# A change to a kernel

A Trainium2 kernel in Tile for eight cores. Each change is traced through the code before it is run; then its result is given, and at the end why.

## The kernel

This version passes the check below.

~~~python
import contextlib
import numpy as np
import concourse.bass as bass
import concourse.tile as tile
from concourse import mybir
from concourse.libnrt import PhysicalAddress, get_dma_mask_from_physical, logical_to_physical_core_id
F32 = mybir.dt.float32
F16 = mybir.dt.float16
BF = mybir.dt.bfloat16
U32 = mybir.dt.uint32
AF = mybir.ActivationFunctionType
OP = mybir.AluOpType
AX = mybir.AxisListType
EPS = 1e-5
POOL_K = (6, 9, 12)
NEG = -60000.0
def input_shard_spec():
    return {"L0_attn_X": (None, ("core_a", "core_b", "hbm"), None)}
def route(arm, rank):
    phys = logical_to_physical_core_id(arm.logical - arm.logical % 8 + rank, arm.node_id_4)
    pa = PhysicalAddress.from_phys(phys, node_id=arm.node_id_4)
    return dict(pid=pa.pnc, routing_id=pa.rid, dma_engine_mask=get_dma_mask_from_physical(int(arm) % 128, phys))
def arrivals(arm, rank):
    phys = logical_to_physical_core_id(arm.logical - arm.logical % 8 + rank, arm.node_id_4)
    return get_dma_mask_from_physical(phys, int(arm) % 128).bit_count()
def kernel(tc, ins, outs):
    nc = tc.nc
    out = outs[0]
    V, S, G, PE, SP = nc.vector, nc.scalar, nc.gpsimd, nc.tensor, nc.sync
    flag_np = np.ones((8, 128), np.float32)
    flag_np[0] = 0.0
    flag_d = nc.inline_tensor(flag_np, name="flagc")
    c16 = np.zeros((128, 268), np.float16)
    c16[:, 0:128] = np.eye(128)
    c16[:, 128:136] = np.arange(8)[None]
    for j in range(2):
        for h in range(4):
            for n in range(10):
                c16[64 * j + 10 * h + n, 136 + h] = 1.0
                c16[n, 140 + 64 * j + 10 * h + n] = 1.0
    c16_d = nc.inline_tensor(c16, name="c16c")
    with (
        tc.sbuf_pool(name="const", bufs=1) as cp,
        tc.sbuf_pool(name="work", bufs=2) as wp,
        tc.psum_pool(name="ps", bufs=1) as pp,
        contextlib.ExitStack() as stack,
    ):
        stack.enter_context(tc.manual_schedule())
        def psA(shape, dt=F32):
            return pp.tile(shape, dt, name="psA", tag="a", bufs=4)
        def psB(shape, dt=F32):
            return pp.tile(shape, dt, name="psB", tag="b", bufs=2)
        def psC(shape, dt=F32):
            return pp.tile(shape, dt, name="psC", tag="c", bufs=1)
        psF = pp.tile([128, 512], F32, name="psF", tag="f", bufs=1)
        zer = cp.tile([128, 512], BF, name="zer")
        V.memset(zer[:], 0.0)
        def fill(n):
            for _ in range(n):
                PE.matmul(psF[:], lhsT=zer[:, 0:128], rhs=zer[:], start=True, stop=True)
        xin = cp.tile([128, 2, 128], BF, name="xin")
        wg = cp.tile([128, 8, 256], BF, name="wg")
        wu = cp.tile([128, 8, 256], BF, name="wu")
        wo = cp.tile([128, 8, 2, 128], BF, name="wo")
        Wg, Wu, Wo = ins["L0_ffn_W_gate"], ins["L0_ffn_W_up"], ins["L0_ffn_W_out"]
        cst = cp.tile([128, 268], F16, name="cst")
        ident = cst[:, 0:128]
        iota = cst[:, 128:136]
        raw1 = cp.tile([16, 256], BF, name="raw1")
        raw2 = cp.tile([10, 128], BF, name="raw2")
        wr = cp.tile([128, 8], BF, name="wr")
        bout = cp.tile([8, 128], BF, name="bout")
        bpr = cp.tile([1, 128], BF, name="bpr")
        bnd = cp.tile([10, 128], BF, name="bnd")
        wrp = cp.tile([128, 4, 64], BF, name="wrp")
        flag = cp.tile([128, 1], F32, name="flag")
        wq = cp.tile([128, 1024], BF, name="wq")
        wk = cp.tile([128, 1024], BF, name="wk")
        wv = cp.tile([128, 1024], BF, name="wv")
        wp_ = cp.tile([128, 8, 128], BF, name="wproj")
        S.dma_start(out=cst[:], in_=c16_d[:, :])
        SP.dma_start(out=xin[:], in_=ins["L0_attn_X"][0, :, :].rearrange("(b p) d -> p b d", p=128))
        S.preload_act_table_set("silu_and_others")
        S.dma_start(out=wg[:, 0:4, :], in_=Wg[0:4, :, :].rearrange("e d m -> d e m"))
        S.dma_start(out=wu[:, 0:4, :], in_=Wu[0:4, :, :].rearrange("e d m -> d e m"))
        G.dma_start(out=raw1[0:8, :], in_=ins["L0_ffn_b_gate"][:, :])
        G.dma_start(out=raw1[8:16, :], in_=ins["L0_ffn_b_up"][:, :])
        G.dma_start(out=wr[:], in_=ins["L0_ffn_W_router"][:, :])
        SP.dma_start(out=wg[:, 4:8, :], in_=Wg[4:8, :, :].rearrange("e d m -> d e m"))
        SP.dma_start(out=wu[:, 4:8, :], in_=Wu[4:8, :, :].rearrange("e d m -> d e m"))
        SP.dma_start(out=wo[:], in_=Wo[:, :, :].rearrange("e (p c) d -> p e c d", c=2))
        G.dma_start(out=bout[:], in_=ins["L0_ffn_b_out"][:, :])
        G.dma_start(out=raw2[0:8, :], in_=ins["L0_attn_bq"][:].rearrange("(c m) -> c m", m=128))
        G.memset(wrp[:], 0.0)
        epst = cp.tile([128, 1], F32, name="epst")
        mh = cp.tile([128, 3], F32, name="mh")
        V.memset(epst[:], EPS)
        V.memset(mh[:], -0.5)
        ident32 = cp.tile([128, 128], F32, name="ident32")
        V.tensor_copy(out=ident32[:], in_=ident)
        identb = cp.tile([16, 16], BF, name="identb")
        V.tensor_copy(out=identb[:], in_=ident[0:16, 0:16])
        ones = cp.tile([1, 128], BF, name="ones")
        V.memset(ones[:], 1.0)
        every = cp.tile([128, 8, 256], BF, name="every")
        xTh = cp.tile([128, 128], F16, name="xTh")
        Vx = cp.tile([128, 3, 16, 65], F16, name="Vx")
        V.memset(Vx[:, 1:3, :, 64:65], 1.0)
        NG = 4
        HG = 4
        ROW = 256 * HG
        RB = 128 * ROW
        E = [cp.tile([128, 2, 256, HG], F16, name=f"E{g}") for g in range(NG)]
        negt = cp.tile([128, 512], F16, name="negt")
        dsk = [nc.dram_tensor(f"dsk{g}", [2 * RB], F16) for g in range(NG)]
        bias = cp.tile([128, 2, 16], F32, name="bias")
        bq8 = cp.tile([128, 10], F32, name="bq8")
        brr = cp.tile([128, 2], F32, name="brr")
        wr32 = cp.tile([128, 8], F32, name="wr32")
        BD = cp.tile([128, 128, 4], BF, name="BD")
        def early_consts():
            ps = psC([128, 2, 16], BF)
            for c in range(2):
                PE.transpose(ps[:, c, :], raw1[:, c::2], identb[:])
            V.tensor_copy(out=bias[:], in_=ps[:])
        def late_loads():
            SP.dma_start(out=wrp[:, :, 0:40], in_=ins["L0_attn_Wr"][:, :].rearrange("e (g f) -> e g f", g=4))
            SP.dma_start(out=wk[:], in_=ins["L0_attn_Wk"][:, :])
            SP.dma_start(out=wq[:], in_=ins["L0_attn_Wq"][:, :])
            SP.dma_start(out=wv[:], in_=ins["L0_attn_Wv"][:, :])
            pid = SP.partition_id()
            SP.dma_start(out=flag[:], in_=flag_d[bass.ds(pid, 1), :].rearrange("r p -> (r p)").unsqueeze(1))
            SP.dma_start(out=wp_[:], in_=ins["L0_attn_Wproj"][:, :].rearrange("(c p) d -> p c d", p=128))
            G.memset(negt[:], NEG)
            G.dma_start(out=bnd[:], in_=ins["L0_attn_b_nd"][:, :])
            G.dma_start(out=raw3[:].rearrange("r (g f) -> r g f", g=2)[:, :, 0:40],
                        in_=ins["L0_attn_br"][:].rearrange("(r g f) -> r g f", r=2, g=2))
            G.dma_start(out=bpr[:], in_=ins["L0_attn_bproj"][:].unsqueeze(0))
            G.memset(every[:], 0.0)
            for g in range(NG):
                G.memset(E[g][:, :, 0, :], NEG)
                SP.dma_start(out=bass.AP(dsk[g], 512, [[ROW, 128], [RB, 2], [1, 512]]),
                             in_=negt[:].unsqueeze(1).to_broadcast([128, 2, 512]))
        raw3 = cp.tile([2, 128], BF, name="raw3")
        V.memset(raw3[:], 0.0)
        bndx = cp.tile([128, 128], F16, name="bndx")
        def late_consts():
            ps = psC([128, 10], BF)
            PE.transpose(ps[:, 0:8], raw2[0:8, :], identb[0:8, 0:8])
            PE.transpose(ps[:, 8:10], raw3[:], identb[0:2, 0:2])
            V.tensor_scalar(out=bq8[:, 0:8], in0=ps[:, 0:8], scalar1=0.125, scalar2=None, op0=OP.mult)
            V.tensor_copy(out=brr[:], in_=ps[:, 8:10])
            ps = psC([128, 128])
            PE.matmul(ps[:], lhsT=cst[0:10, 140:268], rhs=bnd[:], start=True, stop=True)
            S.activation(out=bndx[:], in_=ps[:], func=AF.Copy)
        def late_bd():
            for h in range(4):
                G.tensor_scalar(out=BD[:, :, h], in0=bndx[:, ::-1], scalar1=hm32[:, h:h + 1], scalar2=None, op0=OP.mult)
        hm32 = cp.tile([128, 4], F32, name="hm32")
        V.tensor_copy(out=hm32[:], in_=cst[:, 136:140])
        def ln_stats(xa, b, mv, nm):
            st = wp.tile([128, 6], F32, name="st" + nm, bufs=3)
            V.bn_stats(out=st[:], in_=xa[b])
            V.bn_aggr(out=mv[:, b, :], in_=st[:])
        def ln_rstd(mv, rs, b0, nb):
            V.tensor_scalar(out=rs[:, b0:b0 + nb], in0=mv[:, b0:b0 + nb, 1], scalar1=EPS, scalar2=None, op0=OP.add)
            G.tensor_tensor(out=rs[:, b0:b0 + nb], in0=rs[:, b0:b0 + nb], in1=mh[:, 0:nb], op=OP.pow)
        def ln_norm(xa, b, mv, rs, dst):
            V.tensor_scalar(out=dst, in0=xa[b], scalar1=mv[:, b, 0:1], scalar2=rs[:, b:b + 1],
                            op0=OP.subtract, op1=OP.mult)
        def router_mm(xT32, nb):
            pl = psC([128, nb, 8])
            for b in range(nb):
                PE.matmul(pl[:, b, :], lhsT=xT32[:, b, :], rhs=wr32[:], start=(b == 0), stop=(b == nb - 1))
            return pl
        def router_steps(pl, nb, nm, W, scale=1.0):
            lg = wp.tile([128, nb, 8], F32, name="lg" + nm)
            m8 = wp.tile([128, nb, 8], F32, name="m8" + nm)
            ix = wp.tile([128, nb, 8], U32, name="ix" + nm)
            df = wp.tile([128, nb, 9], F32, name="df" + nm)
            den = wp.tile([128, nb, 9], F32, name="den" + nm)
            ex = wp.tile([128, nb, 9], F32, name="ex" + nm)
            sm = wp.tile([128, nb, 1], F32, name="sm" + nm)
            w2 = wp.tile([128, nb, 2], F32, name="w2" + nm)
            ixf = wp.tile([128, nb, 2], F32, name="ixf" + nm)
            w = wp.tile([128, nb, 8], F32, name="w" + nm)
            wt = wp.tile([128, nb, 8], F32, name="wt" + nm)
            wh = wp.tile([128, nb, 8], F16, name="wh" + nm)
            def s0():
                V.tensor_copy(out=lg[:], in_=pl[:])
                for b in range(nb):
                    V.max(out=m8[:, b, :], in_=lg[:, b, :])
                for b in range(nb):
                    V.max_index(out=ix[:, b, :], in_max=m8[:, b, :], in_values=lg[:, b, :])
                G.tensor_tensor(out=df[:, :, 0:8], in0=lg[:], in1=m8[:, :, 0:1].to_broadcast([128, nb, 8]),
                                op=OP.subtract)
                G.tensor_tensor(out=df[:, :, 8:9], in0=m8[:, :, 1:2], in1=m8[:, :, 0:1], op=OP.subtract)
            def s1():
                S.activation(out=df[:], in_=df[:], func=AF.Tanh, scale=0.5)
                G.tensor_scalar(out=den[:], in0=df[:], scalar1=-1.0, scalar2=1.0, op0=OP.mult, op1=OP.add)
                G.tensor_scalar(out=ex[:], in0=df[:], scalar1=1.0, scalar2=None, op0=OP.add)
            def s2():
                V.reciprocal(out=den[:], in_=den[:])
                G.tensor_tensor(out=ex[:], in0=ex[:], in1=den[:], op=OP.mult)
                G.tensor_copy(out=ixf[:], in_=ix[:, :, 0:2])
            def s3():
                V.reduce_sum(out=sm[:], in_=ex[:, :, 0:8], axis=AX.X)
                G.tensor_scalar(out=sm[:], in0=sm[:], scalar1=1e-8, scalar2=1.0, op0=OP.mult, op1=OP.add)
                G.tensor_tensor(out=sm[:], in0=sm[:], in1=ex[:, :, 8:9], op=OP.add)
                for i, m in ((0, w), (1, wt)):
                    for b in range(nb):
                        G.tensor_scalar(out=m[:, b, :], in0=iota, scalar1=ixf[:, b, i:i + 1], scalar2=None,
                                        op0=OP.is_equal)
            def s4():
                V.reciprocal(out=w2[:, :, 0:1], in_=sm[:])
                if scale != 1.0:
                    V.tensor_scalar(out=w2[:, :, 0:1], in0=w2[:, :, 0:1], scalar1=scale, scalar2=None, op0=OP.mult)
                G.tensor_tensor(out=w2[:, :, 1:2], in0=ex[:, :, 8:9], in1=w2[:, :, 0:1], op=OP.mult)
                for i, m in ((0, w), (1, wt)):
                    G.tensor_tensor(out=m[:], in0=m[:], in1=w2[:, :, i:i + 1].to_broadcast([128, nb, 8]), op=OP.mult)
                G.tensor_tensor(out=w[:], in0=w[:], in1=wt[:], op=OP.add)
                G.tensor_copy(out=wh[:], in_=w[:])
            W["w"], W["wh"] = w, wh
            return [s0, s1, s2, s3, s4]
        def ffn_b(xa, nm, mv, rs, hook0):
            nb = 2
            xh = wp.tile([128, nb, 128], F32, name="xh" + nm, bufs=1)
            xT = cp.tile([128, nb, 128], F16, name="xT" + nm)
            xT32 = cp.tile([128, nb, 128], F32, name="xT32" + nm)
            pt = psA([128, 256])
            for b in range(nb):
                ln_norm(xa, b, mv, rs, xh[:, b, :])
                PE.transpose(pt[:, b * 128:b * 128 + 128], xh[:, b, :], ident32[:])
            V.tensor_copy(out=xT[:].rearrange("p b t -> p (b t)"), in_=pt[:])
            S.activation(out=xT32[:].rearrange("p b t -> p (b t)"), in_=pt[:], func=AF.Copy)
            hook0()
            ys = wp.tile([128, nb, 8, 128], F16, name="ys" + nm, bufs=1)
            hT = wp.tile([128, 16, 256], F16, name="hT" + nm, bufs=1)
            xTf = xT[:].rearrange("p b t -> p (b t)")
            W = {}
            def gu_mm(k):
                e, c = divmod(k, 2)
                pg = psA([128, 2, 256])
                PE.matmul(pg[:, 0, :], lhsT=wg[:, e, c::2], rhs=xTf, start=True, stop=False)
                PE.matmul(pg[:, 1, :], lhsT=wu[:, e, c::2], rhs=xTf, start=False, stop=True)
                return pg
            def gu_act(k, pg):
                e, c = divmod(k, 2)
                sl = wp.tile([128, 256], F16, name="sl" + nm, bufs=4)
                S.activation(out=sl[:], in_=pg[:, 0, :], func=AF.Silu, bias=bias[:, c, e:e + 1], scale=1.0)
                if k in POOL_K:
                    up = wp.tile([128, 256], F16, name="up" + nm, bufs=2)
                    S.activation(out=up[:], in_=pg[:, 1, :], func=AF.Identity, bias=bias[:, c, 8 + e:9 + e])
                    G.tensor_tensor(out=hT[:, k, :], in0=up[:], in1=sl[:], op=OP.mult)
                    return
                V.scalar_tensor_tensor(out=hT[:, k, :], in0=pg[:, 1, :], scalar=bias[:, c, 8 + e:9 + e], in1=sl[:],
                                       op0=OP.add, op1=OP.mult)
            def y_mm(b, half):
                py = psB([128, 4, 128])
                for e in range(4):
                    for c in range(2):
                        k = 2 * (4 * half + e) + c
                        PE.matmul(py[:, e, :], lhsT=hT[:, k, b * 128:b * 128 + 128], rhs=wo[:, 4 * half + e, c, :],
                                  start=(e == 0 and c == 0), stop=(c == 1 and e == 3))
                return py
            def y_act(b, half, py, es):
                for e in es:
                    S.activation(out=ys[:, b, 4 * half + e, :], in_=py[:, e, :], func=AF.Copy,
                                 scale=W["w"][:, b, 4 * half + e:4 * half + e + 1])
            def y_dve(b, half, py, e0):
                V.tensor_tensor(out=ys[:, b, 4 * half + e0:4 * half + 4, :], in0=py[:, e0:4, :],
                                in1=W["w"][:, b, 4 * half + e0:4 * half + 4].unsqueeze(2)
                                .to_broadcast([128, 4 - e0, 128]), op=OP.mult)
            def fin_a(b):
                pz = psA([128, 128])
                PE.matmul(pz[:], lhsT=W["wT"][:, b, :], rhs=bout[:], start=True, stop=False)
                for e in range(4):
                    PE.matmul(pz[:], lhsT=ident, rhs=ys[:, b, e, :], start=False, stop=False)
                return pz
            def fin_b(b, pz):
                for e in range(4, 8):
                    PE.matmul(pz[:], lhsT=ident, rhs=ys[:, b, e, :], start=False, stop=(e == 7))
            steps = []
            q = [gu_mm(0), gu_mm(1), gu_mm(2)]
            py = {}
            for k in range(16):
                if k + 3 < 16:
                    q.append(gu_mm(k + 3))
                if k == 0:
                    steps = router_steps(router_mm(xT32, nb), nb, nm, W)
                gu_act(k, q.pop(0))
                if 1 <= k <= 5:
                    steps[k - 1]()
                if k == 8:
                    py[1] = y_mm(1, 0)
                if k == 10:
                    py[0] = y_mm(0, 0)
                if k == 11:
                    y_dve(1, 0, py[1], 0)
                    pw = psC([8, nb, 128], F16)
                    for b in range(nb):
                        PE.transpose(pw[:, b, :], W["wh"][:, b, :], ident)
                if k == 13:
                    wT = wp.tile([8, nb, 128], F16, name="wT" + nm)
                    S.activation(out=wT[:], in_=pw[:], func=AF.Copy)
                    W["wT"] = wT
                    y_dve(0, 0, py[0], 2)
            y_act(0, 0, py[0], (0, 1))
            p1 = fin_a(1)
            py1 = y_mm(1, 1)
            p0 = fin_a(0)
            py0 = y_mm(0, 1)
            for b, p in ((1, py1), (0, py0)):
                y_act(b, 1, p, (0, 1))
                y_dve(b, 1, p, 2)
            fin_b(1, p1)
            fin_b(0, p0)
            return p0, p1
        def ffn_a(xa, nm, mv, rs, hook0, mid):
            nb = 2
            xh = wp.tile([128, nb, 128], F32, name="xh" + nm, bufs=1)
            xT = cp.tile([128, nb, 128], F16, name="xT" + nm)
            xL = cp.tile([128, nb, 128], F16, name="xL" + nm)
            xT32 = cp.tile([128, nb, 128], F32, name="xT32" + nm)
            pt = psA([128, 256])
            for b in range(nb):
                ln_norm(xa, b, mv, rs, xh[:, b, :])
                PE.transpose(pt[:, b * 128:b * 128 + 128], xh[:, b, :], ident32[:])
            xTf, xLf, x32f = [t[:].rearrange("p b t -> p (b t)") for t in (xT, xL, xT32)]
            V.tensor_copy(out=xTf, in_=pt[:])
            S.activation(out=x32f, in_=pt[:], func=AF.Copy)
            V.tensor_tensor(out=xLf, in0=x32f, in1=xTf, op=OP.subtract)
            hook0()
            hT = wp.tile([128, 16, 256], F16, name="hT" + nm, bufs=1)
            hL = wp.tile([128, 16, 256], F16, name="hL" + nm, bufs=1)
            W = {}
            def gu_mm(k):
                e, c = divmod(k, 2)
                pg = psA([128, 2, 256])
                for i, x in ((0, xTf), (1, xLf)):
                    PE.matmul(pg[:, 0, :], lhsT=wg[:, e, c::2], rhs=x, start=(i == 0), stop=False)
                    PE.matmul(pg[:, 1, :], lhsT=wu[:, e, c::2], rhs=x, start=False, stop=(i == 1))
                return pg
            def gu_act(k, pg):
                e, c = divmod(k, 2)
                sl = wp.tile([128, 256], F32, name="sl" + nm, bufs=3)
                h32 = wp.tile([128, 256], F32, name="h32" + nm, bufs=3)
                S.activation(out=sl[:], in_=pg[:, 0, :], func=AF.Silu, bias=bias[:, c, e:e + 1], scale=1.0)
                V.scalar_tensor_tensor(out=h32[:], in0=pg[:, 1, :], scalar=bias[:, c, 8 + e:9 + e], in1=sl[:],
                                       op0=OP.add, op1=OP.mult)
                return h32
            def h_split(k, h32):
                S.activation(out=hT[:, k, :], in_=h32[:], func=AF.Copy)
                G.tensor_tensor(out=hL[:, k, :], in0=h32[:], in1=hT[:, k, :], op=OP.subtract)
            def y_mm(b, e0, n, py):
                for e in range(e0, e0 + n):
                    for i, h in ((0, hT), (1, hL)):
                        for c in range(2):
                            PE.matmul(py[:, e - e0, :], lhsT=h[:, 2 * e + c, b * 128:b * 128 + 128],
                                      rhs=wo[:, e, c, :], start=(e == e0 and i + c == 0),
                                      stop=(e == e0 + n - 1 and i + c == 2))
            acc = [None, None]
            def y_acc(b, e, src):
                t = wp.tile([128, 128], F32, name=f"acc{b}" + nm, bufs=2)
                V.scalar_tensor_tensor(out=t[:], in0=src, scalar=W["w"][:, b, e:e + 1],
                                       in1=xa[b] if acc[b] is None else acc[b], op0=OP.mult, op1=OP.add)
                acc[b] = t[:]
            q = [gu_mm(0), gu_mm(1), gu_mm(2)]
            hs = {}
            for k in range(16):
                if k + 3 < 16:
                    q.append(gu_mm(k + 3))
                if k == 0:
                    steps = router_steps(router_mm(xT32, nb), nb, nm, W, 0.5)
                hs[k] = gu_act(k, q.pop(0))
                if k >= 1:
                    h_split(k - 1, hs.pop(k - 1))
                if 1 <= k <= 5:
                    steps[k - 1]()
                if k in (6, 7):
                    mid[k - 6]()
                if k == 9:
                    pw = psC([8, nb, 128], F16)
                    for b in range(nb):
                        PE.transpose(pw[:, b, :], W["wh"][:, b, :], ident)
                    wT = wp.tile([8, nb, 128], F16, name="wT" + nm)
                    S.activation(out=wT[:], in_=pw[:], func=AF.Copy)
                if k == 10:
                    pz = psC([128, nb, 128])
                    for b in range(nb):
                        PE.matmul(pz[:, b, :], lhsT=wT[:, b, :], rhs=bout[:], start=(b == 0), stop=(b == 1))
                    for b in range(nb):
                        t = wp.tile([128, 128], F32, name=f"acc{b}" + nm, bufs=2)
                        V.tensor_tensor(out=t[:], in0=pz[:, b, :], in1=xa[b], op=OP.add)
                        acc[b] = t[:]
                if k >= 7 and k % 2 == 1:
                    e = (k - 7) // 2
                    py = psB([128, nb, 128])
                    for b in range(nb):
                        for i, h in ((0, hT), (1, hL)):
                            for c in range(2):
                                PE.matmul(py[:, b, :], lhsT=h[:, 2 * e + c, b * 128:b * 128 + 128], rhs=wo[:, e, c, :],
                                          start=(b + i + c == 0), stop=(b + i + c == 3))
                    hs["py", e] = py
                if k >= 10 and k % 2 == 0:
                    e = (k - 10) // 2
                    py = hs.pop(("py", e))
                    for b in (1, 0):
                        y_acc(b, e, py[:, b, :])
            h_split(15, hs.pop(15))
            for e in range(5, 8):
                py = psB([128, nb, 128])
                for b in (1, 0):
                    for i, h in ((0, hT), (1, hL)):
                        for c in range(2):
                            PE.matmul(py[:, b, :], lhsT=h[:, 2 * e + c, b * 128:b * 128 + 128], rhs=wo[:, e, c, :],
                                      start=(b == 1 and i + c == 0), stop=(b == 0 and i + c == 2))
                hs["py", e] = py
            for e in range(3, 8):
                py = hs.pop(("py", e))
                for b in (1, 0):
                    y_acc(b, e, py[:, b, :])
            return acc
        fill(14)
        mv1 = wp.tile([128, 2, 2], F32, name="mv1")
        rs1 = wp.tile([128, 2], F32, name="rs1")
        for b in range(2):
            ln_stats([xin[:, 0, :], xin[:, 1, :]], b, mv1, "1")
        ln_rstd(mv1, rs1, 0, 2)
        def hook0():
            early_consts()
            V.tensor_copy(out=wr32[:], in_=wr[:])
            late_loads()
            cc_box.append(stack.enter_context(
                tc.collective(replica_groups=[list(range(8))], shared_outs=[xTh[:], every[:]], sems=2)
            ))
        mva = wp.tile([128, 2, 2], F32, name="mva")
        rsa = wp.tile([128, 2], F32, name="rsa")
        xha = wp.tile([128, 2, 128], F16, name="xha", bufs=1)
        xTa = cp.tile([128, 2, 128], F16, name="xTa")
        cc_box = []
        x1b = ffn_a([xin[:, b, :] for b in range(2)], "1", mv1, rs1, hook0, (late_consts, late_bd))
        cc = cc_box[0]
        S.preload_act_table_set("exp_and_others")
        pta = psC([128, 2, 128], F16)
        def flip(b):
            PE.transpose(pta[:, b, :], xha[:, b, :], ident)
        ln_stats(x1b, 1, mva, "a")
        ln_rstd(mva, rsa, 1, 1)
        ln_norm(x1b, 1, mva, rsa, xha[:, 1, :])
        ln_stats(x1b, 0, mva, "a")
        ln_rstd(mva, rsa, 0, 1)
        fill(5)
        flip(1)
        V.tensor_copy(out=xTa[:, 1, :], in_=pta[:, 1, :])
        for arm in tc.SwitchCoreId([mybir.EngineType.Pool]):
            r = arm.logical % 8
            cc.remote_dma(xTh[:], xTa[:, 1, :], remote_sem=cc.sems[0], **route(arm, (r + 1) % 8))
            cc.wait_inc(cc.sems[0], arrivals(arm, (r + 7) % 8), acquire=[xTh[:]])
        ln_norm(x1b, 0, mva, rsa, xha[:, 0, :])
        fill(3)
        flip(0)
        V.tensor_copy(out=xTa[:, 0, :], in_=pta[:, 0, :])
        xTo = xTa[:].rearrange("p b t -> p (b t)")
        RT = cp.tile([128, 2, 256], F16, name="RT")
        for j in range(2):
            pr = psA([128, 256])
            PE.matmul(pr[:], lhsT=wrp[:, 2 * j:2 * j + 2, :].rearrange("p g f -> p (g f)"), rhs=xTo,
                      start=True, stop=True)
            if j == 0:
                V.tensor_scalar(out=RT[:, j, :], in0=pr[:], scalar1=brr[:, j:j + 1], scalar2=None, op0=OP.add)
            else:
                S.activation(out=RT[:, j, :], in_=pr[:], func=AF.Identity, bias=brr[:, j:j + 1])
        Gs = [cp.tile([128, 2, 512], F16, name=f"Gs{g}") for g in range(NG)]
        QT = cp.tile([128, 8, 256], F16, name="QT")
        KT = cp.tile([128, 8, 256], F16, name="KT")
        KH = cp.tile([128, 8, 128], F16, name="KH")
        def g_part(g):
            j, gg = divmod(g, 2)
            for b in range(2):
                pgx = psB([128, 512]) if b else psA([128, 512])
                PE.matmul(pgx[:], lhsT=RT[64 * gg:64 * gg + 40, j, b * 128:b * 128 + 128],
                          rhs=BD[64 * gg:64 * gg + 40, :, :].rearrange("p d h -> p (d h)"), start=True, stop=True)
                if b == 0:
                    S.activation(out=Gs[g][:, b, :], in_=pgx[:], func=AF.Copy)
                else:
                    V.tensor_copy(out=Gs[g][:, b, :], in_=pgx[:])
            SP.dma_start(out=bass.AP(dsk[g], 0, [[ROW, 128], [RB, 2], [1, 512]]), in_=Gs[g][:])
        def q_part(c):
            pq = psA([128, 2, 256])
            for i in range(2):
                PE.matmul(pq[:, i, :], lhsT=wq[:, (c + i) * 128:(c + i) * 128 + 128], rhs=xTo, start=(i == 0),
                          stop=(i == 1))
            for i in range(2):
                S.activation(out=QT[:, c + i, :], in_=pq[:, i, :], func=AF.Identity, bias=bq8[:, c + i:c + i + 1],
                             scale=0.125)
        def k_part(c):
            pk = psB([128, 2, 256])
            for i in range(2):
                PE.matmul(pk[:, i, :], lhsT=wk[:, (c + i) * 128:(c + i) * 128 + 128], rhs=xTo, start=(i == 0),
                          stop=(i == 1))
            V.tensor_copy(out=KT[:, c:c + 2, :], in_=pk[:])
        def kh_part(c):
            pk = psA([128, 4, 128])
            for i in range(4):
                PE.matmul(pk[:, i, :], lhsT=wk[:, (c + i) * 128:(c + i) * 128 + 128], rhs=xTh[:], start=(i == 0),
                          stop=(i == 3))
            V.tensor_copy(out=KH[:, c:c + 4, :], in_=pk[:])
        def v_part(kb, hh, on_act):
            pv = psB([128, 512])
            xk = xTh[:] if kb == 0 else xTa[:, kb - 1, :]
            PE.matmul(pv[:], lhsT=xk, rhs=wv[:, hh * 512:hh * 512 + 512], start=True, stop=True)
            dst = Vx[:, kb, hh * 8:hh * 8 + 8, 0:64]
            src = pv[:].rearrange("p (h d) -> p h d", h=8)
            if kb == 0:
                S.activation(out=dst, in_=src, func=AF.Copy, scale=flag[:, 0:1])
            elif on_act:
                S.activation(out=dst, in_=src, func=AF.Copy)
            else:
                V.tensor_copy(out=dst, in_=src)
        for g in range(4):
            g_part(g)
        for g in range(4):
            SP.dma_start(out=E[g][:, :, 1:256, :].rearrange("p b j h -> p b (j h)"),
                         in_=bass.AP(dsk[g], 0, [[ROW - HG, 128], [RB, 2], [1, 255 * HG]]))
        G.tensor_copy(out=Vx[:, 0, :, 64:65], in_=flag[:, 0:1].unsqueeze(1).to_broadcast([128, 16, 1]))
        q_part(0)
        k_part(0)
        q_part(2)
        k_part(2)
        kh_part(0)
        v_part(1, 0, True)
        v_part(2, 0, False)
        v_part(0, 0, True)
        q_part(4)
        k_part(4)
        q_part(6)
        k_part(6)
        fill(4)
        An = cp.tile([128, 2, 16, 64], F16, name="An")
        AT = cp.tile([128, 8, 256], F16, name="AT")
        PIECES = [(0, 0), (1, 0), (1, 1), (2, 1)]
        WT = {}
        def logits(c):
            pls = []
            for s in range(2):
                pl = psA([128, 512])
                r = slice(64 * s, 64 * s + 64)
                for kb, q0, nq, col in ((1, 0, 256, 128), (2, 128, 128, 384), (0, 0, 128, 0)):
                    kt = KH[r, c, :] if kb == 0 else KT[r, c, (kb - 1) * 128:kb * 128]
                    PE.matmul(pl[:, col:col + nq], lhsT=kt, rhs=QT[r, c, q0:q0 + nq], start=(kb == 1), stop=False)
                pls.append(pl)
            for s in range(2):
                h = 2 * c + s
                g, hl = divmod(h, HG)
                pl = pls[s]
                for i, (kb, q) in enumerate(PIECES):
                    off = 128 * (kb - q)
                    PE.matmul(pl[:, i * 128:i * 128 + 128], lhsT=E[g][:, q, off:off + 128, hl], rhs=ident,
                              start=False, stop=(i == 3))
                wt = wp.tile([128, 512], BF, name="wt", bufs=6)
                S.activation(out=wt[:], in_=pl[:], func=AF.Exp)
                WT[h] = wt
        def av(c):
            pa = psB([128, 2, 2, 65])
            for s in range(2):
                h = 2 * c + s
                for q in range(2):
                    for i2 in range(2):
                        i = 2 * q + i2
                        kb = PIECES[i][0]
                        PE.matmul(pa[:, q, s, :], lhsT=WT[h][:, i * 128:i * 128 + 128], rhs=Vx[:, kb, h, :],
                                  start=(s == 0 and i == 0), stop=(s == 1 and i == 3))
            rc = wp.tile([128, 2, 2, 1], F32, name="rc")
            V.reciprocal(out=rc[:], in_=pa[:, :, :, 64:65])
            V.tensor_tensor(out=An[:, :, 2 * c:2 * c + 2, :], in0=pa[:, :, :, 0:64],
                            in1=rc[:].to_broadcast([128, 2, 2, 64]), op=OP.mult)
        def at(c):
            pt = psC([128, 256], F16)
            for q in range(2):
                PE.transpose(pt[:, q * 128:q * 128 + 128], An[:, q, 2 * c:2 * c + 2, :].rearrange("p h d -> p (h d)"),
                             ident)
            V.tensor_copy(out=AT[:, c, :], in_=pt[:])
        rest = [lambda: kh_part(4), lambda: v_part(2, 1, False), lambda: v_part(1, 1, False), lambda: v_part(0, 1, True)]
        for c in range(8):
            logits(c)
            if c < 4:
                rest[c]()
            if c >= 1:
                av(c - 1)
            if c >= 2:
                at(c - 2)
        S.preload_act_table_set("silu_and_others")
        av(7)
        at(6)
        x2 = cp.tile([128, 2, 128], F32, name="x2")
        mv2 = wp.tile([128, 2, 2], F32, name="mv2")
        rs2 = wp.tile([128, 2], F32, name="rs2")
        pos = []
        perm = ident32[:].rearrange("p (a q) -> p q a", q=2)
        for q in range(2):
            po = psA([128, 128])
            PE.matmul(po[:], lhsT=ones[:], rhs=bpr[:], start=True, stop=False)
            for b in range(2):
                PE.matmul(po[64 * b:64 * b + 64, :], lhsT=perm[:, q, :], rhs=x1b[b], start=False, stop=False)
            for c in range(7):
                PE.matmul(po[:], lhsT=AT[:, c, q::2], rhs=wp_[:, c, :], start=False, stop=False)
            pos.append(po)
        at(7)
        for q in range(2):
            po = pos[q]
            PE.matmul(po[:], lhsT=AT[:, 7, q::2], rhs=wp_[:, 7, :], start=False, stop=True)
            st = wp.tile([128, 6], F32, name="st2", bufs=3)
            V.bn_stats(out=st[:], in_=po[:])
            V.bn_aggr(out=mv2[:, q, :], in_=st[:])
        ln_rstd(mv2, rs2, 0, 2)
        fill(6)
        def keep_x2():
            for q in range(2):
                S.activation(out=x2[:, q, :], in_=pos[q][:], func=AF.Copy)
        pz = ffn_b([p[:] for p in pos], "2", mv2, rs2, keep_x2)
        x3 = cp.tile([128, 2, 128], BF, name="x3")
        for b in (1, 0):
            V.scalar_tensor_tensor(out=x3[:, b, :], in0=pz[b][:], scalar=0.5, in1=x2[:, b, :], op0=OP.mult, op1=OP.add)
        for arm in tc.SwitchCoreId([mybir.EngineType.Pool]):
            r = arm.logical % 8
            cc.remote_dma(every[:, r, :], x3[:].rearrange("p b d -> p (b d)"), remote_sem=cc.sems[1], **route(arm, 0))
            if r == 0:
                tot = sum(arrivals(arm, k) for k in range(8))
                cc.wait_inc(cc.sems[1], tot, acquire=[every[:]])
        SP.dma_start(out=out[0, :, :].rearrange("(r p b) d -> p r (b d)", b=2, p=128), in_=every[:])
~~~

## The check

Each version is built for the chip and then run in the instruction-level simulator with its race detector on. The run must end, and the outputs must be finite and agree with the reference within bounds. A version can fail by a data race, a semaphore race, a deadlock, NaN or inf, wrong values, a read of memory that it has not written, or a refusal by the build. The simulator fills memory that was never written with NaN and refuses most reads of bytes that still belong to an earlier tile. Tile gives a tile its slot at its first write; tiles of one tag take their slots in the order in which the code first writes them, while other ready work may be reordered; a deadlock over slots is found when the kernel is built.

## Change 1, to the kernel above

~~~diff
--- before.py
+++ after.py
@@ -110,7 +110,8 @@
         HG = 4
         ROW = 256 * HG
         RB = 128 * ROW
-        E = [cp.tile([128, 2, 256, HG], F16, name=f"E{g}") for g in range(NG)]
+        Eall = cp.tile([128, NG, 2, 256, HG], F16, name="Eall")
+        E = [Eall[:, g] for g in range(NG)]
         negt = cp.tile([128, 512], F16, name="negt")
         dsk = [nc.dram_tensor(f"dsk{g}", [2 * RB], F16) for g in range(NG)]
         bias = cp.tile([128, 2, 16], F32, name="bias")
@@ -539,6 +540,14 @@
         fill(4)
         An = cp.tile([128, 2, 16, 64], F16, name="An")
         AT = cp.tile([128, 8, 256], F16, name="AT")
+        rcall = cp.tile([128, 8, 2, 2], F32, name="rcall")
+        rcf = rcall[:].rearrange("p c q s -> p (c q s)")
+        okt = cp.tile([128, 32], BF, name="okt")
+        onec = cp.tile([128, 1], BF, name="onec")
+        G.memset(onec[:], 1.0)
+        big = cp.tile([1, 128], BF, name="big")
+        G.memset(big[:], 65536.0)
+        good = cp.tile([1, 1], mybir.dt.int32, name="good")
         PIECES = [(0, 0), (1, 0), (1, 1), (2, 1)]
         WT = {}
         def logits(c):
@@ -571,16 +580,74 @@
                         kb = PIECES[i][0]
                         PE.matmul(pa[:, q, s, :], lhsT=WT[h][:, i * 128:i * 128 + 128], rhs=Vx[:, kb, h, :],
                                   start=(s == 0 and i == 0), stop=(s == 1 and i == 3))
-            rc = wp.tile([128, 2, 2, 1], F32, name="rc")
-            V.reciprocal(out=rc[:], in_=pa[:, :, :, 64:65])
+            V.reciprocal(out=rcall[:, c, :, :].unsqueeze(3), in_=pa[:, :, :, 64:65])
+            if c == 7:
+                row_check()
             V.tensor_tensor(out=An[:, :, 2 * c:2 * c + 2, :], in0=pa[:, :, :, 0:64],
-                            in1=rc[:].to_broadcast([128, 2, 2, 64]), op=OP.mult)
+                            in1=rcall[:, c, :, :].unsqueeze(3).to_broadcast([128, 2, 2, 64]), op=OP.mult)
+        def row_check():
+            V.tensor_scalar(out=okt[:], in0=rcf, scalar1=1e-18, scalar2=None, op0=OP.is_ge)
+            V.scalar_tensor_tensor(out=okt[:], in0=rcf, scalar=1e18, in1=okt[:], op0=OP.is_le, op1=OP.mult)
+            pn = psF[0:1, 0:32]
+            PE.matmul(pn, lhsT=onec[:], rhs=okt[:], start=True, stop=True)
+            V.tensor_reduce(out=good[:], in_=pn, axis=AX.X, op=OP.min)
         def at(c):
             pt = psC([128, 256], F16)
             for q in range(2):
                 PE.transpose(pt[:, q * 128:q * 128 + 128], An[:, q, 2 * c:2 * c + 2, :].rearrange("p h d -> p (h d)"),
                              ident)
             V.tensor_copy(out=AT[:, c, :], in_=pt[:])
+        def exact_softmax():
+            hrow = wp.tile([1, 128], BF, name="hrow")
+            V.tensor_scalar(out=hrow[:], in0=big[:], scalar1=flag[0:1, 0:1], scalar2=-65536.0, op0=OP.mult, op1=OP.add)
+            plx = [psA([128, 2, 256]) for s in range(2)]
+            pax = [psB([128, 2, 2, 65]) for par in range(2)]
+            ptx = psC([128, 4, 128], F16)
+            with tc.For_i(0, 4, 1) as g:
+                for par in range(2):
+                    c = g * 2 + par
+                    qc = wp.tile([128, 256], F16, name="qc")
+                    kc = wp.tile([128, 384], F16, name="kc")
+                    V.tensor_copy(out=qc[:], in_=QT[:, bass.ds(c, 1), :].rearrange("p o t -> p (o t)"))
+                    V.tensor_copy(out=kc[:, 0:128], in_=KH[:, bass.ds(c, 1), :].rearrange("p o t -> p (o t)"))
+                    V.tensor_copy(out=kc[:, 128:384], in_=KT[:, bass.ds(c, 1), :].rearrange("p o t -> p (o t)"))
+                    pa = pax[par]
+                    for s in range(2):
+                        pl = plx[s]
+                        r = slice(64 * s, 64 * s + 64)
+                        for q in range(2):
+                            PE.matmul(pl[:, q, :], lhsT=qc[r, 128 * q:128 * q + 128],
+                                      rhs=kc[r, 128 * q:128 * q + 256], start=(q == 0), stop=False)
+                        PE.matmul(pl[:, 0, 0:128], lhsT=ones[:], rhs=hrow[:], start=False, stop=False)
+                        for q in range(2):
+                            PE.matmul(pl[:, q, :], lhsT=ident,
+                                      rhs=Eall[:, bass.ds(g, 1), q, :, 2 * par + s].rearrange("p o j -> p (o j)"),
+                                      start=False, stop=(q == 1))
+                        mx = wp.tile([128, 2], F32, name="mx")
+                        V.reduce_max(out=mx[:], in_=pl[:], axis=AX.X)
+                        V.tensor_scalar(out=mx[:], in0=mx[:], scalar1=-1.0, scalar2=None, op0=OP.mult)
+                        pe = wp.tile([128, 2, 256], F16, name="pe")
+                        for q in range(2):
+                            S.activation(out=pe[:, q, :], in_=pl[:, q, :], func=AF.Exp, bias=mx[:, q:q + 1])
+                        ptw = ptx
+                        for i in range(4):
+                            PE.transpose(ptw[:, i, :], pe[:, i // 2, (i % 2) * 128:(i % 2) * 128 + 128], ident)
+                        wt = wp.tile([128, 4, 128], F16, name="wtx")
+                        V.tensor_copy(out=wt[:], in_=ptw[:])
+                        for i in range(4):
+                            PE.matmul(pa[:, i // 2, s, :], lhsT=wt[:, i, :],
+                                      rhs=Vx[:, PIECES[i][0], bass.ds(c * 2 + s, 1), :].rearrange("p o d -> p (o d)"),
+                                      start=(s == 0 and i == 0), stop=(s == 1 and i == 3))
+                    rcx = wp.tile([128, 2, 2, 1], F32, name="rcx")
+                    V.reciprocal(out=rcx[:], in_=pa[:, :, :, 64:65])
+                    anx = wp.tile([128, 2, 128], F16, name="anx")
+                    V.tensor_tensor(out=anx[:].rearrange("p q (s d) -> p q s d", s=2), in0=pa[:, :, :, 0:64],
+                                    in1=rcx[:].to_broadcast([128, 2, 2, 64]), op=OP.mult)
+                    pt = ptx[:, 0:2, :].rearrange("p i t -> p (i t)")
+                    for q in range(2):
+                        PE.transpose(ptx[:, q, :], anx[:, q, :], ident)
+                    V.tensor_copy(out=AT[:, bass.ds(c, 1), :].rearrange("p o t -> p (o t)"), in_=pt)
+            proj(range(8))
         rest = [lambda: kh_part(4), lambda: v_part(2, 1, False), lambda: v_part(1, 1, False), lambda: v_part(0, 1, True)]
         for c in range(8):
             logits(c)
@@ -596,20 +663,25 @@
         x2 = cp.tile([128, 2, 128], F32, name="x2")
         mv2 = wp.tile([128, 2, 2], F32, name="mv2")
         rs2 = wp.tile([128, 2], F32, name="rs2")
-        pos = []
         perm = ident32[:].rearrange("p (a q) -> p q a", q=2)
-        for q in range(2):
-            po = psA([128, 128])
-            PE.matmul(po[:], lhsT=ones[:], rhs=bpr[:], start=True, stop=False)
-            for b in range(2):
-                PE.matmul(po[64 * b:64 * b + 64, :], lhsT=perm[:, q, :], rhs=x1b[b], start=False, stop=False)
-            for c in range(7):
-                PE.matmul(po[:], lhsT=AT[:, c, q::2], rhs=wp_[:, c, :], start=False, stop=False)
-            pos.append(po)
+        pos = [psA([128, 128]) for q in range(2)]
+        def proj(cs):
+            for q in range(2):
+                po = pos[q]
+                for c in cs:
+                    if c == 0:
+                        PE.matmul(po[:], lhsT=ones[:], rhs=bpr[:], start=True, stop=False)
+                        for b in range(2):
+                            PE.matmul(po[64 * b:64 * b + 64, :], lhsT=perm[:, q, :], rhs=x1b[b], start=False, stop=False)
+                    PE.matmul(po[:], lhsT=AT[:, c, q::2], rhs=wp_[:, c, :], start=False, stop=(c == 7))
+        proj(range(7))
         at(7)
+        proj([7])
+        ngood = nc.values_load(good[0:1, 0:1], min_val=0, max_val=128)
+        with tc.If(ngood < 128, preferred_fallthrough_block=False):
+            exact_softmax()
         for q in range(2):
             po = pos[q]
-            PE.matmul(po[:], lhsT=AT[:, 7, q::2], rhs=wp_[:, 7, :], start=False, stop=True)
             st = wp.tile([128, 6], F32, name="st2", bufs=3)
             V.bn_stats(out=st[:], in_=po[:])
             V.bn_aggr(out=mv2[:, q, :], in_=st[:])
~~~

### Trace

1. Diff, hunk by hunk.
 - `Eall` replaces four `E{g}` tiles; `E[g]` becomes the view `Eall[:, g]`.
 - New const tiles: `rcall` [128,8,2,2] F32, `okt` [128,32] BF, `onec`, `big`, and `good` [1,1] int32.
 - `av(c)` writes reciprocals into `rcall[:, c]`, and at c=7 calls `row_check`, which uses `psF[0:1, 0:32]`.
 - `exact_softmax` is new: tags a (2), b (2), c (1), several `wp` tiles, and a `For_i` of 4 trips.
 - The projection becomes `proj(cs)`, with `pos` taken up front. `values_load` and `tc.If` come before `bn_stats`.

2. `Eall` bytes. Each old `E{g}` held 2*256*4*2 = 4096 bytes per partition. `Eall` holds 4*4096 = 16384, so the total is unchanged. `E[g][:, :, 0, :]` gives [128,2,4] and `E[g][:, :, 1:256, :]` gives [128,2,255,4], folded to [128,2,1020]; the DMA source has 255*HG = 1020. In `logits`, `E[g][:, q, off:off + 128, hl]` is [128,128] with step 4, as before. Indexing a view is already done with `ident[0:16, 0:16]`. Row 0 comes from Pool memsets and rows 1..255 from SP DMAs for each g, so every byte read has a writer. Sharing one tile can add ordering between groups, but no wait points backward: all fills precede all reads in code.

3. Are all 32 columns of `rcf` written before `row_check` reads them? `av(c - 1)` runs for c = 1..7, which writes c = 0..6. `av(7)` writes `rcall[:, 7]` by `V.reciprocal(...)` and only then calls `row_check()`. The output shape [128,2,2,1] matches `pa[:, :, :, 64:65]`. The multiply broadcasts [128,2,2,1] to [128,2,2,64], the same arithmetic as with `rc`. The 32 columns are complete.

4. `row_check` legality. `tensor_scalar` turns F32 into 0/1 in BF. The next op has in0 `rcf` F32 and in1 `okt`, output `okt` in place at the same addresses; both SBUF inputs start at partition 0. The matmul has K=128, M=1, N=32 and writes 128 bytes of `psF`'s bank, start=True. Each good column sums 128 ones in fp32, exactly 128. `tensor_reduce` min reads one PSUM input and writes int32 to SBUF; a min accumulates nothing, so precision is not lost. VectorE may read PSUM.

5. Can the read of `psF` clash with a fill? `fill(4)` precedes `logits` on PE; `fill(6)` follows the `If`. `pn` comes after `fill(4)` in PE order, and the reduce waits for `pn`. `psF` is a tracked tile, so `fill(6)` waits for the reduce; `good` is also loaded before the `If`, ahead of `fill(6)`.

6. Circular wait at c=7? V: reciprocal, compare, compare, reduce, multiply. PE: av(7) matmuls, `pn`, then `at(6)`. The `pn` matmul needs only the compares; the reduce needs only `pn`; `at(6)` needs An of c=6, already multiplied. In `at(6)` the tag-c tile needs `at(5)`'s copy, earlier on V. No cycle forms.

7. `proj` against the old loop. `proj(range(7))`: for q=0, c=0 opens with the bias (start=True), two x1 matmuls, then c=0..6 with stop=False; q=1 does the same. `at(7)`, then `proj([7])` with stop=True. The order of adds in each bank is identical. `pos` now comes from two `psA` calls before any write, but slots are given at first write: q=0, then q=1, as before. `proj` and `row_check` are both defined before the first call that reaches them.

8. Which branch runs? Passing inputs give finite row sums without a max subtraction. Core 0's column for kb=0 is 0 through `flag`, but its diagonal kb pieces give positive sums. Masked entries add -60000, whose exp is 0. Reciprocals outside 1e-18..1e18 would need sums beyond e^±41, which is unlikely for normalised activations. So `good` = 128, `ngood < 128` is false, and the body is skipped. The range given, 0..128, covers the value.

9. Does the body build? The slots first. Tag a has 4: `pos` holds 2, and `plx` takes the 2 left after `logits(7)`'s two tiles were read by Exp. Tag b has 2: av(6) and av(7) are finished with. Tag c has 1: `at(7)`'s copy frees it. Bytes: `plx` 2048, `pax` 2*2*65*4 = 1040, `ptx` 4*128*2 = 1024; each fits a bank. None of the three is used after the loop, so `ffn_b` finds tags b and c free, and in tag a two slots beside `pos`; its `pt` takes one, as before.

10. Indices of the loop. g=0, par=0: c=0, heads 0,1, E group 0, hl 0,1. g=1, par=1: c=3, heads 6,7, group 1, hl 2,3; head 6 = 4*1+2. g=3, par=1: c=7, heads 14,15, hl 2,3. All are in bounds. Key windows: q=0 takes kc 0:256 (KH, KT block 0); q=1 takes 128:384. `PIECES` agrees with `i // 2`. E at off 0 or 128 matches columns 0..255.

11. Body operands. Transposes take F16 into F16 PSUM. `hrow` is a [1,128] BF row against `ones` [1,128]. `big` and `flag[0:1, 0:1]` start at partition 0. `mx` gets [128,2] from [128,2,256]. In `pl`, q=0 clears the bank and q=1 overwrites clear bits, so the later adds are right. In `pa`, only s=0, i=0 starts the bank. Dynamic offsets lie on free dimensions, leaving partitions to dim 0, as the Trainium skill's SBUF page requires. The body would give right values if taken.

12. Activation tables. `silu_and_others` is preloaded before the `If`, and the body uses Exp. On the skipped path the silu set remains. How loads are placed around the join is not printed; a reload would be harmless.

13. Does an `If`, with a `For_i` inside, under `manual_schedule` and an open collective break semaphores? The skipped body performs no reset. `cc.sems[0]` was already waited on by Pool, and `sems[1]` is used only after `ffn_b`. `SwitchCoreId` already branches in this kernel. The builder's rules here are not printed.

14. The read of `good` by the engines: its writer is the V reduce, and `values_load` reads the tile by its own name, so Tile orders the two. `onec` and `big` are written by Pool memsets before use. Space grows by roughly 8 KiB over about 110 KiB of main tiles, far under 208.

15. Weighing. No fault was found. The riskiest new access is the register load of `good` steering every engine; `V.tensor_reduce(out=good[:], in_=pn, ...)`, a tracked write of the whole tile before the load, closes it. The residual risk is a build refusal in the conditional loop. The version is expected to pass.

Verdict before the run: it passes the check (chance of passing: 75 in 100).

### Result

The version passed the check.

## Why change 1 passed

A near version deadlocked:

~~~text
concourse.bass_interp.DeadlockException: Deadlock detected!
Tile psA_2106 (needed by I-2088, BassTileLoopBlock from kernel.py::603) is waiting for a slot of tag 'a' of pool 'ps' (bufs=4); only 2 of that tag's slots are held (by psA_2043, psA_2044), but this control-flow block can't start until as many are free as its body uses.
If the tiles on a line above must be live at the same time, raise bufs= for their tag or give some of them another tag.
Core 0, ins I-2220, InstMatmult from kernel.py::670 deadlocked waiting for instruction I-2088, BassTileLoopBlock from kernel.py::603 to start in instruction I-2220
[cut]
~~~

From that version to this one:

~~~diff
--- before.py
+++ after.py
@@ -601,4 +601,7 @@
             hrow = wp.tile([1, 128], BF, name="hrow")
             V.tensor_scalar(out=hrow[:], in0=big[:], scalar1=flag[0:1, 0:1], scalar2=-65536.0, op0=OP.mult, op1=OP.add)
+            plx = [psA([128, 2, 256]) for s in range(2)]
+            pax = [psB([128, 2, 2, 65]) for par in range(2)]
+            ptx = psC([128, 4, 128], F16)
             with tc.For_i(0, 4, 1) as g:
                 for par in range(2):
@@ -609,7 +612,7 @@
                     V.tensor_copy(out=kc[:, 0:128], in_=KH[:, bass.ds(c, 1), :].rearrange("p o t -> p (o t)"))
                     V.tensor_copy(out=kc[:, 128:384], in_=KT[:, bass.ds(c, 1), :].rearrange("p o t -> p (o t)"))
-                    pa = psB([128, 2, 2, 65])
+                    pa = pax[par]
                     for s in range(2):
-                        pl = psA([128, 2, 256])
+                        pl = plx[s]
                         r = slice(64 * s, 64 * s + 64)
                         for q in range(2):
@@ -627,5 +630,5 @@
                         for q in range(2):
                             S.activation(out=pe[:, q, :], in_=pl[:, q, :], func=AF.Exp, bias=mx[:, q:q + 1])
-                        ptw = psC([128, 4, 128], F16)
+                        ptw = ptx
                         for i in range(4):
                             PE.transpose(ptw[:, i, :], pe[:, i // 2, (i % 2) * 128:(i % 2) * 128 + 128], ident)
@@ -641,8 +644,8 @@
                     V.tensor_tensor(out=anx[:].rearrange("p q (s d) -> p q s d", s=2), in0=pa[:, :, :, 0:64],
                                     in1=rcx[:].to_broadcast([128, 2, 2, 64]), op=OP.mult)
-                    pt = psC([128, 256], F16)
+                    pt = ptx[:, 0:2, :].rearrange("p i t -> p (i t)")
                     for q in range(2):
-                        PE.transpose(pt[:, q * 128:q * 128 + 128], anx[:, q, :], ident)
-                    V.tensor_copy(out=AT[:, bass.ds(c, 1), :].rearrange("p o t -> p (o t)"), in_=pt[:])
+                        PE.transpose(ptx[:, q, :], anx[:, q, :], ident)
+                    V.tensor_copy(out=AT[:, bass.ds(c, 1), :].rearrange("p o t -> p (o t)"), in_=pt)
             proj(range(8))
         rest = [lambda: kh_part(4), lambda: v_part(2, 1, False), lambda: v_part(1, 1, False), lambda: v_part(0, 1, True)]
~~~

The place where it could most easily have broken is the slot budget of the loop inside `exact_softmax`. Tag 'a' has `bufs=4`. `pos` stays live across the `If`, because `proj(range(8))` writes it and `bn_stats` reads it afterwards, so two slots are held and two are free.

The near version called `pl = psA([128, 2, 256])` inside the loop body, in 2 passes of `par` times 2 of `s`. Its message names a `psA` tile needed by the `BassTileLoopBlock`, says only 2 of the tag's slots are held, and gives the rule: the block "can't start until as many are free as its body uses". The two holders are likely the `pos` tiles. With two free, the body's demand must have exceeded two; the message does not print the number.

Here `plx = [psA([128, 2, 256]) for s in range(2)]` stands before `tc.For_i`, and the body only reuses `plx[s]`, so two tiles fit the two free slots. `pax` (two, tag 'b', `bufs=2`) and `ptx` (one, tag 'c', `bufs=1`) keep the other tags within budget in the same way.

The main path holds because `row_check()` runs after the c=7 reciprocal and `good` is written before `values_load`. That the body was skipped is likely; the result does not print the branch.

On a chip. No chip run of this version is shown, and a pass in the simulator leaves that open.

The trace in hindsight. The forecast was right. Step 9 decided it: `pos` holds 2 of tag 'a' and `plx` takes the remaining 2. It missed the sharper rule, as the message puts it, that this control-flow block "can't start until as many are free as its body uses", which makes it essential here that the body uses only the two tag 'a' tiles of `plx` in place of four `psA` calls.

Step 8 is sound as arithmetic: the diagonal pieces give positive sums, and reciprocals at 1e±18 do mean sums near e^±41 (ln 1e18 = 41.4). Step 13 is loose in "`cc.sems[0]` was already waited on by Pool": `cc.wait_inc` there itself only declares the count and holds no engine, and the later reads of `xTh`, in `kh_part` and `v_part`, wait for it. Those reads stand before the `If` in the code, so the verdict is not touched.

Step 8 rests on a guess about the inputs, steps 12 and 13 on unprinted builder rules. The result settles that the conditional loop builds; it does not show the body's values, which likely were not run.

To carry over. When a dynamic loop is added to a Tile kernel and tiles that its body does not use hold slots of a tag across it, as `pos` does here, count the slots of that tag held by tiles live across the loop plus the tiles its body takes, against `bufs`; the loop block starts only when as many are free as its body takes.
